# A change to a kernel

A Trainium2 kernel in raw Bass. Each change is traced through the code before it is run; then its result is given, and at the end why.

## The inputs

From the reference program:

~~~python
kernel_name = 'mk_gnn_preln_d4_gnn_r32_c58b31'
~~~

The reference program's inputs, by name, type and shape:

~~~text
x: float32 [50000, 128]
src: int32 [25000]
dst: int32 [25000]
edge_type_9: int32 [25000]
L0_gnn_W_msg: float32 [128, 128]
L0_gnn_b_msg: float32 [128]
L0_gnn_edge_embed: float32 [9, 128]
L0_gnn_W_ih: float32 [384, 128]
L0_gnn_W_hh: float32 [384, 128]
L0_gnn_b_ih: float32 [384]
L0_gnn_b_hh: float32 [384]
L1_gnn_W: float32 [128, 128]
L1_gnn_virtual_node: float32 [1, 128]
L2_gnn_coeffs_t: float32 [3]
L2_gnn_lin_weight: float32 [3, 128, 128]
L2_gnn_lin_bias: float32 [3, 128]
L2_gnn_att_src: float32 [3, 1, 4, 32]
L2_gnn_att_dst: float32 [3, 1, 4, 32]
L3_gnn_W1_l: float32 [128, 128]
L3_gnn_b1: float32 [128]
L3_gnn_W1_r: float32 [128, 128]
L3_gnn_W2_l: float32 [128, 128]
L3_gnn_b2: float32 [128]
L3_gnn_W2_r: float32 [128, 128]
~~~

## The kernel

This version passes the check below. Parts that the changes do not touch are left out, as marked.

~~~python
import concourse.bass as bass
from concourse import mybir
from concourse.alu_op_type import AluOpType as ALU
from contextlib import ExitStack
F32 = mybir.dt.float32
I32 = mybir.dt.int32
BF16 = mybir.dt.bfloat16
ACT = mybir.ActivationFunctionType
AX_X = mybir.AxisListType.X
P = 128
D = 128
NODES = 50000
# ... lines 13 to 16 left out
GROUP = 4
# ... lines 18 to 36 left out
def held(eng, reg, value):
    if isinstance(value, int):
        return value
    eng.reg_add(reg, value, 0)
    return eng.snap(reg)
def due(value):
    return not isinstance(value, int) or value > 0
# ... lines 44 to 228 left out
def edge_pass(nc, K, tag, table, sums, width, norm, node_stream=None, mean=False, into=False):
# ... lines 230 to 232 left out
    with ExitStack() as st:
# ... lines 234 to 265 left out
        if node_stream == "colsum":
            nr = c.sb(n("node_rn"), [P, PER, GROUP * 2]); nh = c.sb(n("node_h"), [P, PER, GROUP * D])
# ... lines 268 to 274 left out
        if stream:
            @block.sync
            def _(sp):
                rows = rows_by_group(table, D)
                def load(i, m):
# ... lines 280 to 285 left out
                    sp.dma_start(nx[:, m, :], rows[:, bass.ds(q * (GROUP * D), GROUP * D)]).then_inc(s_nx[m], 16)
# ... lines 287 to 293 left out
        def _(pool):
            reg = pool.alloc_register(n("pool_count"))
# ... lines 296 to 298 left out
            def gather_index(i, half):
                a = half * HALF
                pool.tensor_copy(gi[:, a:a + HALF], K["src_idx"][:, bass.ds(i * RING + a, HALF)]).then_inc(s_gi, 1)
            def gather(i, k):
# ... lines 303 to 306 left out
                idx_count = held(pool, reg, i * 2 + k // HALF + 1)
                pool.wait_ge(s_start, 1)
                pool.wait_ge(s_gi, idx_count)
                if due(count):
                    count = held(pool, reg, count)
# ... lines 312 to 320 left out
            def body(i):
                last = isinstance(i, int) and i == STEPS - 1
                for k in range(RING):
                    if k % HALF == 0:
# ... lines 325 to 333 left out
                        pool.tensor_copy(si[:, k:k + HALF],
                                         idx[:, bass.ds(i * RING + k, HALF)]).then_inc(s_si, 1)
                    if not last:
                        gather(i + 1, k)
                    idx_count = held(pool, reg, i * 2 + k // HALF + 1)
# ... lines 339 to 342 left out
                    run_count = held(pool, reg, i * RING + k + 1)
# ... lines 344 to 347 left out
                    if into:
                        if k >= HALF or due(i):
                            turn = held(pool, reg, sc0 + (i * 16 + 16 if k >= HALF else i * 16))
# ... lines 351 to 367 left out
        def _(v):
            reg = v.alloc_register(n("vector_count"))
# ... lines 370 to 374 left out
            def node_group(i, m):
# ... lines 376 to 380 left out
                count = held(v, reg, q + 1)
# ... lines 382 to 387 left out
                v.tensor_copy(K["node_mv"][:, bass.ds(q * (2 * GROUP), 2 * GROUP)], nmv[:, m, :]).then_inc(s_nu, 1)
            def body(i):
                for half in (0, 1):
                    a = half * HALF
                    u = i * 2 + half
                    if norm:
# ... lines 394 to 397 left out
                        count = held(v, reg, u + 1)
# ... lines 399 to 411 left out
                    for k in range(a, a + HALF):
# ... lines 413 to 421 left out
                        same = K["same"][:, bass.ds(col, 1)]
# ... lines 423 to 425 left out
                        if onehot:
                            if due(col):
                                v.wait_ge(s_hot, col)
                            v.scalar_tensor_tensor(run[:, k, D:width], prev[:, D:width], same,
                                                   K["onehot"][:, bass.ds(col, 1), :].rearrange("p a t -> p (a t)"),
                                                   ALU.mult, ALU.add).then_inc(s_hot, 1)
                        if mean:
# ... lines 433 to 435 left out
                            v.tensor_scalar(res[:, k, :], run[:, k, :], K["inv_edge"][:, bass.ds(col, 1)], None,
                                            ALU.mult).then_inc(s_res, 1)
                        if node_stream == "colsum":
                            if due(col):
                                v.wait_ge(s_ac, col)
                            v.scalar_tensor_tensor(acc[:], h[:, k, :], K["valid"][:, bass.ds(col, 1)], acc[:],
# ... lines 442 to 460 left out
        if norm:
            @block.scalar
            def _(act):
                reg = act.alloc_register(n("act_count"))
                def node_group(i, m):
# ... lines 466 to 469 left out
                    act.copy(nr[:, m, :], K["node_rn"][:, bass.ds(q * (2 * GROUP), 2 * GROUP)]).then_inc(s_nr, 1)
# ... lines 471 to 526 left out
def finish_stats(nc, K, tag):
    with ExitStack() as st:
        c = Ctx(nc, st)
        sd = c.sb(f"{tag}_sd", [P, TILES])
        s_sd = c.sem(f"{tag}_sd_done"); s_v = c.sem(f"{tag}_rstd_done")
        block = c.phase()
        mv = K["node_mv"][:].rearrange("p (j t) -> p j t", t=2)
        rn = K["node_rn"][:].rearrange("p (j t) -> p j t", t=2)
        @block.scalar
        def _(act):
            act.activation(sd[:], mv[:, :, 1], ACT.Sqrt, bias=K["eps"][:, 0:1]).then_inc(s_sd, 1)
        @block.vector
        def _(v):
            v.wait_ge(s_sd, 1)
            v.reciprocal(rn[:, :, 0], sd[:]).then_inc(s_v, 1)
            v.wait_ge(s_v, 1)
            v.scalar_tensor_tensor(rn[:, :, 1], mv[:, :, 0], -1.0, rn[:, :, 0], ALU.mult, ALU.mult)
def gru_nodes(nc, K, x_in, x_out):
    with ExitStack() as st:
        c = Ctx(nc, st)
        x = c.sb("gru_x", [P, GROUP, GROUP * D]); ag = c.sb("gru_sum", [P, GROUP, GROUP, WIDE])
        rn = c.sb("gru_rn", [P, GROUP, 2 * GROUP])
        hn = c.sb("gru_hn", [P, 2, GROUP * D]); hT = c.sb("gru_hT", [P, 2, GROUP * D])
        aT = c.sb("gru_aT", [P, 2, GROUP * D]); cT = c.sb("gru_cT", [STACK, 2, GROUP * D], BF16)
        cb = c.sb("gru_counts", [P, 2, GROUP, STACK], BF16); ident_b = c.sb("gru_ident", [P, P], BF16)
        r = c.sb("gru_r", [P, 2, GROUP * D]); z = c.sb("gru_z", [P, 2, GROUP * D])
        t = c.sb("gru_t", [P, 2, GROUP * D]); u = c.sb("gru_u", [P, 2, GROUP * D])
        nn = c.sb("gru_n", [P, 2, GROUP * D]); d = c.sb("gru_d", [P, 2, GROUP * D])
        e = c.sb("gru_e", [P, 2, GROUP * D]); hw = c.sb("gru_new", [P, 2, GROUP * D])
        xo = c.sb("gru_xo", [P, GROUP, GROUP * D])
        bs = c.sb("gru_bn", [P, GROUP, GROUP, 6]); mv = c.sb("gru_mv", [P, GROUP, 2 * GROUP])
        pA, pB, pO, pR, pZ, pI, pH = (c.ps(f"gru_p{k}", [P, GROUP * D]) for k in "ABORZIH")
        pC = c.ps("gru_pC", [STACK, GROUP * D], BF16)
        s_x = [c.sem(f"gru_x_in{k}") for k in range(GROUP)]
        s_a = [c.sem(f"gru_sum_in{k}") for k in range(GROUP)]
        s_o = [c.sem(f"gru_out{k}") for k in range(GROUP)]
        s_rn = c.sem("gru_rn_done"); s_hn = c.sem("gru_hn_done"); s_ta = c.sem("gru_h_transposed")
        s_tb = c.sem("gru_sum_transposed"); s_tc = c.sem("gru_counts_transposed")
        s_hT = c.sem("gru_hT_done"); s_aT = c.sem("gru_aT_done"); s_cT = c.sem("gru_cT_done")
        s_hi = c.sem("gru_counts_high"); s_lo = c.sem("gru_counts_low")
        s_gr = c.sem("gru_gate_r"); s_gh = c.sem("gru_gate_h"); s_gi = c.sem("gru_gate_i"); s_gz = c.sem("gru_gate_z")
        s_r = c.sem("gru_r_done"); s_z = c.sem("gru_z_done"); s_t = c.sem("gru_t_done"); s_u = c.sem("gru_u_done")
        s_n = c.sem("gru_n_done"); s_d = c.sem("gru_d_done"); s_e = c.sem("gru_e_done"); s_h = c.sem("gru_new_done")
        s_to = c.sem("gru_new_transposed"); s_xo = c.sem("gru_xo_done"); s_bn = c.sem("gru_bn_done")
        s_mv = c.sem("gru_mv_done"); s_st = c.sem("gru_stats_done")
        s_k = c.sem("gru_const")
        zero = c.sb("gru_zero", [P, GROUP * D]); s_zero = c.sem("gru_zero_ready"); s_clr = c.sem("gru_cleared")
        block = c.phase()
        xr, ar, xw = rows_by_group(x_in, D), rows_by_group(K["ag_wide"], WIDE), rows_by_group(x_out, D)
        clear = rows_by_group(K["ag"], D)
        W = GROUP * D
        @block.sync
        def _(sp):
            def store(q, k):
                sp.wait_ge(s_xo, q + 1)
                sp.dma_start(xw[:, bass.ds(q * W, W)], xo[:, k, :]).then_inc(s_o[k], 16)
            def body(i):
                for k in range(GROUP):
                    q = i * GROUP + k
                    if due(q - GROUP + 1):
                        sp.wait_ge(s_xo, q - GROUP + 1)
                        sp.wait_ge(s_hn, q - GROUP + 1)
                    sp.dma_start(x[:, k, :], xr[:, bass.ds(q * W, W)]).then_inc(s_x[k], 16)
                    if due(q - GROUP + 1):
                        sp.wait_ge(s_tb, q - GROUP + 1)
                        sp.wait_ge(s_lo, q - GROUP + 1)
                    sp.dma_start(ag[:, k, :, :], ar[:, bass.ds(q * (GROUP * WIDE), GROUP * WIDE)]
                                 .rearrange("p (j w) -> p j w", w=WIDE)).then_inc(s_a[k], 16)
                    if not due(q):
                        sp.wait_ge(s_zero, 1)
                    sp.dma_start(clear[:, bass.ds(q * W, W)], zero[:]).then_inc(s_clr, 16)
                    if due(q - 2):
                        store(q - 3, (k - 3) % GROUP)
            looped(sp, body, GROUPS // GROUP)
            for q in range(GROUPS - 3, GROUPS):
                store(q, q % GROUP)
            for k in range(GROUP):
                sp.wait_ge(s_o[k], 16 * (GROUPS // GROUP))
            sp.wait_ge(s_clr, 16 * GROUPS)
        @block.gpsimd
# ... lines 607 to 616 stand in the diff
                if due(q - 1):
                    n3 = held(pool, reg, q - 1)
                    pool.wait_ge(s_k, 1)
                    pool.wait_ge(s_ta, n3)
                for j in range(GROUP):
                    ins = pool.tensor_scalar(hn[:, k % 2, j * D:(j + 1) * D], x[:, k, j * D:(j + 1) * D],
                                             rn[:, k, 2 * j:2 * j + 1], rn[:, k, 2 * j + 1:2 * j + 2],
                                             ALU.mult, ALU.add)
                ins.then_inc(s_hn, 1)
            def mix(q, b):
                pool.wait_ge(s_n, q + 1)
                pool.tensor_tensor(d[:, b, :], hT[:, b, :], nn[:, b, :], ALU.subtract).then_inc(s_d, 1)
                pool.wait_ge(s_d, q + 1)
                pool.wait_ge(s_z, q + 1)
                if due(q - 1):
                    pool.wait_ge(s_h, q - 1)
                pool.tensor_tensor(e[:, b, :], d[:, b, :], z[:, b, :], ALU.mult).then_inc(s_e, 1)
            def body(i):
                for k in range(GROUP):
                    q = i * GROUP + k
                    normalise(i, q, k)
                    if due(q - 1):
                        mix(q - 2, k % 2)
            looped(pool, body, GROUPS // GROUP)
            mix(GROUPS - 2, 0)
            mix(GROUPS - 1, 1)
        @block.scalar
        def _(act):
            def gates(q, b):
                act.wait_ge(s_gr, q + 1)
                act.activation(r[:, b, :], pR[:], ACT.Sigmoid, bias=K["b_rz"][:, 0:1]).then_inc(s_r, 1)
                act.wait_ge(s_u, q + 1)
                if due(q - 1):
                    act.wait_ge(s_h, q - 1)
                act.activation(nn[:, b, :], u[:, b, :], ACT.Tanh, bias=K["b_n"][:, 0:1]).then_inc(s_n, 1)
                act.wait_ge(s_gz, q + 1)
                if due(q - 1):
                    act.wait_ge(s_e, q - 1)
                act.activation(z[:, b, :], pZ[:], ACT.Sigmoid, bias=K["b_rz"][:, 1:2]).then_inc(s_z, 1)
            def copies(q, b):
                act.wait_ge(s_tb, q + 1)
                if due(q - 1):
                    act.wait_ge(s_gz, q - 1)
                act.activation(aT[:, b, :], pB[:], ACT.Identity).then_inc(s_aT, 1)
                act.wait_ge(s_ta, q + 1)
                if due(q - 1):
                    act.wait_ge(s_d, q - 1)
                act.activation(hT[:, b, :], pA[:], ACT.Relu).then_inc(s_hT, 1)
            def body(i):
                for k in range(GROUP):
                    q = i * GROUP + k
                    copies(q, k % 2)
                    if due(q):
                        gates(q - 1, (k - 1) % 2)
            looped(act, body, GROUPS // GROUP)
            gates(GROUPS - 1, 1)
        @block.vector
        def _(v):
            reg = v.alloc_register("gru_vector")
            v.tensor_copy(ident_b[:], K["ident"][:]).then_inc(s_k, 1)
            v.memset(zero[:], 0.0).then_inc(s_zero, 1)
            def split(i, q, k):
                counts = ag[:, k, :, D:WIDE].unsqueeze(2).to_broadcast([P, GROUP, SPLIT, SLOTS])
                high, low = (cb[:, k % 2, :, a:a + STACK // 2].rearrange("p j (n t) -> p j n t", t=SLOTS)
                             for a in (0, STACK // 2))
                v.wait_ge(s_a[k], i * 16 + 16)
                if due(q - 1):
                    v.wait_ge(s_tc, q - 1)
                v.tensor_copy(high, counts).then_inc(s_hi, 1)
                v.wait_ge(s_hi, q + 1)
                v.tensor_tensor(low, counts, high, ALU.subtract).then_inc(s_lo, 1)
            def new(q, b):
                v.wait_ge(s_e, q + 1)
                if due(q - 1):
                    v.wait_ge(s_to, q - 1)
                v.tensor_tensor(hw[:, b, :], e[:, b, :], nn[:, b, :], ALU.add).then_inc(s_h, 1)
            def copy_counts(q, b):
                v.wait_ge(s_tc, q + 1)
                if due(q - 1):
                    v.wait_ge(s_gz, q - 1)
# ... lines 697 to 711 left out
            def stats(q, k):
# ... lines 713 to 716 left out
                count = held(v, reg, q + 1)
                v.wait_ge(s_k, 1)
# ... lines 719 to 723 left out
                v.tensor_copy(K["node_mv"][:, bass.ds(q * (2 * GROUP), 2 * GROUP)], mv[:, k, :]).then_inc(s_st, 1)
# ... lines 725 to 747 left out
        def _(pe):
# ... lines 749 to 766 left out
                    pe.wait_ge(s_xo, q)
                for j in range(GROUP):
                    ins = pe.transpose(pO[:, j * D:(j + 1) * D], hw[:, b, j * D:(j + 1) * D], ident[:])
                ins.then_inc(s_to, 1)
            def gates(q, b, more=True):
                pe.wait_ge(s_aT, q + 1)
                pe.wait_ge(s_cT, q + 1)
                pe.wait_ge(s_hT, q + 1)
                for p, g, parts, done, free in ((pR, 0, "hic", s_gr, s_r), (pH, 2, "h", s_gh, s_t),
                                                (pI, 2, "ic", s_gi, s_u), (pZ, 1, "hic", s_gz, s_z)):
                    if due(q):
                        pe.wait_ge(free, q)
                    for part in parts:
                        w, rhs = {"h": (K["w_hh"], hT), "i": (K["w_in"], aT), "c": (K["emb_in"], cT)}[part]
                        ins = pe.matmul(p[:], w[:, g * D:(g + 1) * D], rhs[:, b, :],
                                        start=(part == parts[0]), stop=(part == parts[-1]))
                    ins.then_inc(done, 1)
                    if p is pR and more:
                        turn_counts(q + 1, 1 - b)
                    if p is pH and due(q):
                        back(q - 1, 1 - b)
            def turn_rows(q, b):
                pe.wait_ge(s_hn, q + 1)
                if due(q):
                    pe.wait_ge(s_hT, q)
                for j in range(GROUP):
                    ins = pe.transpose(pA[:, j * D:(j + 1) * D], hn[:, b, j * D:(j + 1) * D], ident[:])
                ins.then_inc(s_ta, 1)
            def body(i):
                for k in range(GROUP):
                    q = i * GROUP + k
                    turn_sums(i, q, k)
                    turn_rows(q, k % 2)
                    if due(q):
                        gates(q - 1, (k - 1) % 2)
                    else:
                        turn_counts(q, k % 2)
            looped(pe, body, GROUPS // GROUP)
            gates(GROUPS - 1, 1, more=False)
            back(GROUPS - 1, 1)
def gin_nodes(nc, K, x_in, x_out):
    with ExitStack() as st:
        c = Ctx(nc, st)
        W = GROUP * D
        x = c.sb("gin_x", [P, GROUP, W]); ag = c.sb("gin_sum", [P, GROUP, W])
        rn = c.sb("gin_rn", [P, GROUP, 2 * GROUP]); hn = c.sb("gin_hn", [P, 2, W]); tr = c.sb("gin_t", [P, 2, W])
        tT = c.sb("gin_tT", [P, 2, W]); xo = c.sb("gin_xo", [P, GROUP, W])
        bs = c.sb("gin_bn", [P, 2, GROUP, 6]); mv = c.sb("gin_mv", [P, 2, GROUP, 2])
        sd = c.sb("gin_sd", [P, 2, GROUP]); rs = c.sb("gin_rs", [P, 2, GROUP]); nm = c.sb("gin_nm", [P, 2, GROUP])
        h2 = c.sb("gin_h2", [P, 2, W]); h2T = c.sb("gin_h2T", [P, 2, W])
        xt = c.sb("gin_xt", [P, GROUP, GROUP, XT_W]); ad = c.sb("gin_ad", [P, GROUP, GROUP, HEADS])
        pA = [c.ps(f"gin_pA{b}", [P, W]) for b in range(2)]; pB = [c.ps(f"gin_pB{b}", [P, W]) for b in range(2)]
        pC = [c.ps(f"gin_pC{b}", [P, W]) for b in range(2)]; pD = [c.ps(f"gin_pD{b}", [P, 2, XT_W]) for b in range(2)]
        s_x = [c.sem(f"gin_x_in{k}") for k in range(GROUP)]; s_a = [c.sem(f"gin_sum_in{k}") for k in range(GROUP)]
        s_o = [c.sem(f"gin_x_out{k}") for k in range(GROUP)]; s_xs = [c.sem(f"gin_xt_out{k}") for k in range(GROUP)]
        s_as = [c.sem(f"gin_ad_out{k}") for k in range(GROUP)]
        s_k = c.sem("gin_const"); s_rn = c.sem("gin_rn_done"); s_hn = c.sem("gin_hn_done"); s_tr = c.sem("gin_t_done")
        s_ta = c.sem("gin_t_turned"); s_tT = c.sem("gin_tT_done"); s_mb = c.sem("gin_product"); s_xo = c.sem("gin_xo_done")
        s_bn = c.sem("gin_bn_done"); s_mv = c.sem("gin_mv_done"); s_sd = c.sem("gin_sd_done"); s_rs = c.sem("gin_rs_done")
        s_nm = c.sem("gin_nm_done"); s_h2 = c.sem("gin_h2_done"); s_tc = c.sem("gin_h2_turned")
        s_h2T = c.sem("gin_h2T_done"); s_md = c.sem("gin_xt_product"); s_xt = c.sem("gin_xt_done"); s_ad = c.sem("gin_ad_done")
        block = c.phase()
        xr, ar, xw = rows_by_group(x_in, D), rows_by_group(K["ag"], D), rows_by_group(x_out, D)
        xtw, adw = rows_by_group(K["xt"], XT_W), rows_by_group(K["ad"], HEADS)
        N = GROUPS // GROUP
        @block.sync
        def _(sp):
            def body(i):
                for k in range(GROUP):
                    q = i * GROUP + k
                    if due(q - GROUP + 1):
                        sp.wait_ge(s_xo, q - GROUP + 1)
                    sp.dma_start(x[:, k, :], xr[:, bass.ds(q * W, W)]).then_inc(s_x[k], 16)
                    sp.dma_start(ag[:, k, :], ar[:, bass.ds(q * W, W)]).then_inc(s_a[k], 16)
            looped(sp, body, N)
            for k in range(GROUP):
                sp.wait_ge(s_o[k], 16 * N)
                sp.wait_ge(s_xs[k], 16 * N)
                sp.wait_ge(s_as[k], 16 * N)
        @block.gpsimd
# ... lines 847 to 856 stand in the diff
                if due(q - 1):
                    n3 = held(pool, reg, q - 1)
                    pool.wait_ge(s_k, 1)
                    pool.wait_ge(s_tr, n3)
                for j in range(GROUP):
                    ins = pool.tensor_scalar(hn[:, k % 2, j * D:(j + 1) * D], x[:, k, j * D:(j + 1) * D],
                                             rn[:, k, 2 * j:2 * j + 1], rn[:, k, 2 * j + 1:2 * j + 2],
                                             ALU.mult, ALU.add)
                ins.then_inc(s_hn, 1)
            def normalise_new(q, k):
                b = k % 2
                n1 = held(pool, reg, q + 1)
                pool.wait_ge(s_k, 1)
                pool.wait_ge(s_nm, n1)
                if due(q - 1):
                    n2 = held(pool, reg, q - 1)
                    pool.wait_ge(s_k, 1)
                    pool.wait_ge(s_tc, n2)
                for j in range(GROUP):
                    ins = pool.tensor_scalar(h2[:, b, j * D:(j + 1) * D], xo[:, k, j * D:(j + 1) * D],
                                             rs[:, b, j:j + 1], nm[:, b, j:j + 1], ALU.mult, ALU.add)
                ins.then_inc(s_h2, 1)
            def body(i):
                for k in range(GROUP):
                    q = i * GROUP + k
                    normalise(i, q, k)
                    if due(q - 1):
                        normalise_new(q - 2, (k - 2) % GROUP)
            looped(pool, body, N)
            normalise_new(GROUPS - 2, GROUP - 2)
            normalise_new(GROUPS - 1, GROUP - 1)
        @block.scalar
        def _(act):
            def turned(q, b):
                act.wait_ge(s_ta, q + 1)
                act.activation(tT[:, b, :], pA[b][:], ACT.Identity, bias=K["v_col"][:, 0:1]).then_inc(s_tT, 1)
            def deviation(q, b):
                act.wait_ge(s_mv, q + 1)
                if due(q - 1):
                    act.wait_ge(s_rs, q - 1)
                act.activation(sd[:, b, :], mv[:, b, :, 1], ACT.Sqrt, bias=K["eps"][:, 0:1]).then_inc(s_sd, 1)
            def turned_new(q, b):
                act.wait_ge(s_tc, q + 1)
                act.activation(h2T[:, b, :], pC[b][:], ACT.Relu).then_inc(s_h2T, 1)
            def rows(q, k, stored):
                act.wait_ge(s_md, q + 1)
                if due(stored):
                    act.wait_ge(s_xs[k], stored)
                    act.wait_ge(s_as[k], stored)
                act.activation(xt[:, k, 0:2, :], pD[0][:], ACT.Identity)
                act.activation(xt[:, k, 2:4, :], pD[1][:], ACT.Identity).then_inc(s_xt, 1)
                act.wait_ge(s_xt, q + 1)
                act.copy(ad[:, k, :, :], xt[:, k, :, D + HEADS:XT_W]).then_inc(s_ad, 1)
            def store_x(q, k):
                act.wait_ge(s_xo, q + 1)
                act.dma_start(xw[:, bass.ds(q * W, W)], xo[:, k, :]).then_inc(s_o[k], 16)
            def store_xt(q, k):
                act.wait_ge(s_ad, q + 1)
                act.dma_start(xtw[:, bass.ds(q * (GROUP * XT_W), GROUP * XT_W)].rearrange("p (j w) -> p j w", w=XT_W),
                             xt[:, k, :, :]).then_inc(s_xs[k], 16)
                act.dma_start(adw[:, bass.ds(q * (GROUP * HEADS), GROUP * HEADS)].rearrange("p (j w) -> p j w", w=HEADS),
                             ad[:, k, :, :]).then_inc(s_as[k], 16)
            def body(i):
                for k in range(GROUP):
                    q = i * GROUP + k
                    turned(q, k % 2)
                    if due(q):
                        deviation(q - 1, (k - 1) % 2)
                    if due(q - 2):
                        turned_new(q - 3, (k - 3) % 2)
                    if due(q - 3):
                        rows(q - 4, k, (i - 1) * 16)
                    if due(q - 1):
                        store_x(q - 2, (k - 2) % GROUP)
                    if due(q - 4):
                        store_xt(q - 5, (k - 5) % GROUP)
            looped(act, body, N, peel=2)
            deviation(GROUPS - 1, 1)
            rows(GROUPS - 4, 0, (N - 1) * 16)
            store_xt(GROUPS - 5, GROUP - 1)
# ... lines 937 to 944 left out
        def _(v):
            reg = v.alloc_register("gin_vector")
            v.memset(sd[:], 1.0).then_inc(s_k, 1)
            def add_sums(i, q, k):
                v.wait_ge(s_hn, q + 1)
# ... lines 950 to 960 left out
            def stats(q, k):
# ... lines 962 to 968 left out
                count = held(v, reg, q + 1)
                v.wait_ge(s_k, 1)
# ... lines 971 to 1044 left out
def gat_gather(nc, K, G):
    at = earlier(K, gathered=16 * STEPS, scattered=16 * STEPS)
    g0, sc0 = at["gathered"], at["scattered"]
    with ExitStack() as st:
# ... lines 1049 to 1056 left out
        def _(pool):
            reg = pool.alloc_register("gat_pool")
            pool.memset(a[:], 0.0).then_inc(s_start, 1)
            pool.wait_ge(s_start, 1)
            def body(i):
                for k in range(RING):
                    if k % HALF == 0:
# ... lines 1064 to 1068 left out
                        pool.tensor_copy(gi[:, k:k + HALF], K["src_idx"][:, bass.ds(i * RING + k, HALF)]).then_inc(s_gi, 1)
                        pool.tensor_copy(di[:, k:k + HALF], K["dst_row"][:, bass.ds(i * RING + k, HALF)]).then_inc(s_di, 1)
                    n = held(pool, reg, i * 2 + k // HALF + 1)
# ... lines 1072 to 1074 left out
                    if due(i):
                        n = held(pool, reg, i * RING - RING + k + 1)
# ... lines 1077 to 1085 left out
        def _(act):
            def body(i):
                for k in range(RING):
                    act.wait_ge(s_start, 1)
                    act.wait_ge(s_g[k], g0 + i * 16 + 16)
                    act.copy(G["rows"][:, bass.ds(i * RING + k, 1), :].rearrange("p a w -> p (a w)"),
# ... lines 1092 to 1094 left out
        def _(v):
            def body(i):
                for k in range(RING):
                    v.wait_ge(s_g[k], g0 + i * 16 + 16)
                    v.wait_ge(s_a[k], sc0 + i * 16 + 16)
                    v.tensor_tensor(G["alpha"][:, bass.ds(i * RING + k, 1), :].rearrange("p a w -> p (a w)"),
# ... lines 1101 to 1137 left out
def gat_sum(nc, K, G, x):
    at = earlier(K, scattered=16 * STEPS, fix_written=16)
    sc0 = at["scattered"]
    with ExitStack() as st:
# ... lines 1142 to 1163 left out
        def _(pool):
            reg = pool.alloc_register("gsum_pool")
            def body(i):
                for k in range(RING):
                    if k % HALF == 0:
# ... lines 1169 to 1172 left out
                        pool.tensor_copy(si[:, k:k + HALF],
                                         K["add_idx_whole"][:, bass.ds(i * RING + k, HALF)]).then_inc(s_si, 1)
                    count = held(pool, reg, i * 2 + k // HALF + 1)
                    pool.wait_ge(s_clear, 2)
                    pool.wait_ge(s_si, count)
                    count = held(pool, reg, i * RING + k + 1)
                    pool.wait_ge(s_clear, 2)
                    pool.wait_ge(s_res, count)
                    if k >= HALF or due(i):
                        turn = held(pool, reg, sc0 + (i * 16 + 16 if k >= HALF else i * 16))
# ... lines 1183 to 1199 left out
        def _(v):
# ... lines 1201 to 1203 left out
            def body(i):
                if due(i):
                    v.wait_ge(s_run, i * RING)
                rows = G["rows"][:, bass.ds(i * RING, RING), 0:D].rearrange("p c (h e) -> p c h e", h=HEADS)
                w = G["weight"][:, bass.ds(i * RING, RING), :].unsqueeze(3).to_broadcast([P, RING, HEADS, HD])
                v.tensor_tensor(wr[:].rearrange("p c (h e) -> p c h e", h=HEADS), rows, w, ALU.mult).then_inc(s_w, 1)
                v.wait_ge(s_w, i + 1)
                for k in range(RING):
                    col = i * RING + k
                    rescale = G["rescale"][:, bass.ds(col, 1), :].rearrange("p a h -> p (a h)")
                    rden = G["alpha"][:, bass.ds(col, 1), :].rearrange("p a h -> p (a h)")
# ... lines 1215 to 1218 left out
                    if due(col):
                        v.wait_ge(s_hd, col)
                        v.scalar_tensor_tensor(hd[:], run[:, (k - 1) % RING, :], K["head_end"][:, bass.ds(col - 1, 1)],
# ... lines 1222 to 1239 left out
            step(v.tensor_reduce(mt[:], cm[:], AX_X, ALU.max))
            step(v.tensor_tensor(mt[:], mt[:], G["head_top"][:], ALU.max))
            v.tensor_copy(mb[:], mt[:].unsqueeze(2).to_broadcast([P, HEADS, P])).then_inc(s_mb, 1)
            step(v.tensor_tensor(hs[:], G["head_top"][:], mt[:], ALU.subtract))
            v.wait_ge(s_pm, 1)
            for h in range(HEADS):
                ins = v.tensor_scalar(dd[:, h, :], pm[:, h, :], G["tail_top"][:, h:h + 1], 0.0, ALU.subtract, ALU.max)
            ins.then_inc(s_dd, 1)
            v.wait_ge(s_ex, 2)
            v.tensor_tensor(ge[:], ge[:], K["carry_qp"][:].unsqueeze(1).to_broadcast([P, HEADS, P]), ALU.mult).then_inc(s_ge, 1)
            step(v.tensor_tensor(heads(num[:, 0:D]), heads(hd[:]), spread(hs[:]), ALU.mult))
            step(v.tensor_tensor(num[:, D:D + HEADS], G["head_den"][:], hs[:], ALU.mult))
            v.wait_ge(s_pc, 1)
            step(v.tensor_tensor(num[:], num[:], pc[:], ALU.add))
            step(v.tensor_scalar(rd[:], num[:, D:D + HEADS], 1e-16, None, ALU.add))
            step(v.reciprocal(rd[:], rd[:]))
            v.tensor_tensor(heads(fixed[:]), heads(num[:, 0:D]), spread(rd[:]), ALU.mult).then_inc(s_fd, 1)
        @block.tensor
        def _(pe):
            pe.wait_ge(s_tb, 1)
            for h in range(HEADS):
                ins = pe.transpose(pt[:, h, :], tb[:, h, :], K["ident"][:])
            ins.then_inc(s_pt, 1)
            pe.wait_ge(s_mb, 1)
            for h in range(HEADS):
                ins = pe.transpose(pm[:, h, :], mb[:, h, :], K["ident"][:])
            ins.then_inc(s_pm, 1)
            pe.wait_ge(s_ge, 1)
            for h in range(HEADS):
                pe.matmul(pc[:, h * HD:(h + 1) * HD], ge[:, h, :], run[:, RING - 1, h * HD:(h + 1) * HD],
                          start=True, stop=True)
                ins = pe.matmul(pc[:, D + h:D + h + 1], ge[:, h, :], G["tail_den"][:, h:h + 1],
                                start=True, stop=True)
            ins.then_inc(s_pc, 1)
def sage_first(nc, K, x_in, u_out, y_out):
    with ExitStack() as st:
        c = Ctx(nc, st)
        W = GROUP * D
        x = c.sb("s1_x", [P, GROUP, W]); ag = c.sb("s1_sum", [P, GROUP, W]); rn = c.sb("s1_rn", [P, GROUP, 2 * GROUP])
        hn = c.sb("s1_hn", [P, 2, W]); hT = c.sb("s1_hT", [P, 2, W])
        aT = c.sb("s1_aT", [P, 2, W]); hA = c.sb("s1_h1", [P, 2, W]); xb = c.sb("s1_xb", [P, GROUP, W])
        uo = c.sb("s1_u", [P, GROUP, W]); yo = c.sb("s1_y", [P, GROUP, W])
        pA = c.ps("s1_pA", [P, W]); pB = c.ps("s1_pB", [P, W]); pC = c.ps("s1_pC", [P, W])
        pU = [c.ps(f"s1_pU{b}", [P, W]) for b in range(2)]; pY = [c.ps(f"s1_pY{b}", [P, W]) for b in range(2)]
        s_x = [c.sem(f"s1_x_in{k}") for k in range(GROUP)]; s_a = [c.sem(f"s1_sum_in{k}") for k in range(GROUP)]
        s_uo = [c.sem(f"s1_u_out{k}") for k in range(GROUP)]; s_yo = [c.sem(f"s1_y_out{k}") for k in range(GROUP)]
        s_k = c.sem("s1_const"); s_rn = c.sem("s1_rn_done"); s_hn = c.sem("s1_hn_done"); s_xb = c.sem("s1_xb_done")
        s_ta = c.sem("s1_h_turned"); s_tb = c.sem("s1_mean_turned"); s_hT = c.sem("s1_hT_done")
        s_aT = c.sem("s1_aT_done"); s_mc = c.sem("s1_product"); s_hA = c.sem("s1_h1_done"); s_md = c.sem("s1_product2")
        s_u = c.sem("s1_u_done"); s_y = c.sem("s1_y_done")
        block = c.phase()
        xr, ar = rows_by_group(x_in, D), rows_by_group(K["ag"], D)
        uw, yw = rows_by_group(u_out, D), rows_by_group(y_out, D)
        N = GROUPS // GROUP
        @block.sync
        def _(sp):
            def store(q, k):
                sp.wait_ge(s_u, q + 1)
                sp.dma_start(uw[:, bass.ds(q * W, W)], uo[:, k, :]).then_inc(s_uo[k], 16)
                sp.wait_ge(s_y, q + 1)
                sp.dma_start(yw[:, bass.ds(q * W, W)], yo[:, k, :]).then_inc(s_yo[k], 16)
            def body(i):
                for k in range(GROUP):
                    q = i * GROUP + k
                    if due(q - GROUP + 1):
                        sp.wait_ge(s_xb, q - GROUP + 1)
                        sp.wait_ge(s_tb, q - GROUP + 1)
                    sp.dma_start(x[:, k, :], xr[:, bass.ds(q * W, W)]).then_inc(s_x[k], 16)
                    sp.dma_start(ag[:, k, :], ar[:, bass.ds(q * W, W)]).then_inc(s_a[k], 16)
                    if due(q - 2):
                        store(q - 3, (k - 3) % GROUP)
            looped(sp, body, N)
            for q in range(GROUPS - 3, GROUPS):
                store(q, q % GROUP)
            for k in range(GROUP):
                sp.wait_ge(s_uo[k], 16 * N)
                sp.wait_ge(s_yo[k], 16 * N)
        @block.gpsimd
        def _(pool):
            reg = pool.alloc_register("s1_pool")
# ... lines 1320 to 1329 stand in the diff
                    if due(q - 1):
                        n3 = held(pool, reg, q - 1)
                        pool.wait_ge(s_k, 1)
                        pool.wait_ge(s_ta, n3)
                    for j in range(GROUP):
                        ins = pool.tensor_scalar(hn[:, k % 2, j * D:(j + 1) * D], x[:, k, j * D:(j + 1) * D],
                                                 rn[:, k, 2 * j:2 * j + 1], rn[:, k, 2 * j + 1:2 * j + 2],
                                                 ALU.mult, ALU.add)
                    ins.then_inc(s_hn, 1)
                    if due(q - GROUP + 1):
                        pool.wait_ge(s_y, q - GROUP + 1)
                    pool.tensor_tensor(xb[:, k, :].rearrange("p (j d) -> p j d", d=D),
                                       x[:, k, :].rearrange("p (j d) -> p j d", d=D),
                                       K["b2_bc"][:].unsqueeze(1).to_broadcast([P, GROUP, D]), ALU.add).then_inc(s_xb, 1)
            looped(pool, body, N)
        @block.scalar
        def _(act):
            def body(i):
                for k in range(GROUP):
                    q = i * GROUP + k
                    act.wait_ge(s_ta, q + 1)
                    act.activation(hT[:, k % 2, :], pA[:], ACT.Relu).then_inc(s_hT, 1)
                    if due(q):
                        copy_u(q - 1, (k - 1) % GROUP, (i if k >= 1 else i - 1) * 16)
                    act.wait_ge(s_mc, q + 1)
                    act.activation(hA[:, k % 2, :], pC[:], ACT.Relu, bias=K["b1"][:, 0:1]).then_inc(s_hA, 1)
            def copy_u(q, k, stored):
                act.wait_ge(s_md, q + 1)
                if due(stored):
                    act.wait_ge(s_uo[k], stored)
                act.activation(uo[:, k, :], pU[k % 2][:], ACT.Identity).then_inc(s_u, 1)
            looped(act, body, N, peel=2)
            copy_u(GROUPS - 1, GROUP - 1, (N - 1) * 16)
        @block.vector
        def _(v):
            v.memset(aT[:], 0.0).then_inc(s_k, 1)
            v.wait_ge(s_k, 1)
            def add(q, k, stored):
                v.wait_ge(s_md, q + 1)
                v.wait_ge(s_xb, q + 1)
                if due(stored):
                    v.wait_ge(s_yo[k], stored)
                v.tensor_tensor(yo[:, k, :], pY[k % 2][:], xb[:, k, :], ALU.add).then_inc(s_y, 1)
            def body(i):
                for k in range(GROUP):
                    q = i * GROUP + k
                    v.wait_ge(s_tb, q + 1)
                    v.tensor_copy(aT[:, k % 2, :], pB[:]).then_inc(s_aT, 1)
                    if due(q):
                        add(q - 1, (k - 1) % GROUP, (i if k >= 1 else i - 1) * 16)
            looped(v, body, N, peel=2)
            add(GROUPS - 1, GROUP - 1, (N - 1) * 16)
        @block.tensor
        def _(pe):
            def second(q, k):
                pe.wait_ge(s_hA, q + 1)
                if due(q - 1):
                    pe.wait_ge(s_u, q - 1)
                    pe.wait_ge(s_y, q - 1)
                for bank, w in ((pU, 0), (pY, D)):
                    for j in range(GROUP):
                        ins = pe.matmul(bank[k % 2][:, j * D:(j + 1) * D], hA[:, k % 2, j * D:(j + 1) * D],
                                        K["w2lr"][:, w:w + D], start=True, stop=True)
                ins.then_inc(s_md, 1)
            def body(i):
                for k in range(GROUP):
                    q = i * GROUP + k
                    b = k % 2
                    pe.wait_ge(s_hn, q + 1)
                    if due(q):
                        pe.wait_ge(s_hT, q)
                    for j in range(GROUP):
                        ins = pe.transpose(pA[:, j * D:(j + 1) * D], hn[:, b, j * D:(j + 1) * D], K["ident"][:])
                    ins.then_inc(s_ta, 1)
                    pe.wait_ge(s_a[k], i * 16 + 16)
                    if due(q):
                        pe.wait_ge(s_aT, q)
                    for j in range(GROUP):
                        ins = pe.transpose(pB[:, j * D:(j + 1) * D], ag[:, k, j * D:(j + 1) * D], K["ident"][:])
                    ins.then_inc(s_tb, 1)
# ... lines 1410 to 1417 left out
def program(nc, A, out):
    with ExitStack() as st:
        c = Ctx(nc, st)
        K = {"counts": dict(gathered=0, scattered=0, fix_rows=0, fix_written=0)}
        for name, shape in (("ident", [P, P]), ("ones", [P, 1]), ("eps", [P, 1]), ("real", [P, 1]), ("valid", [P, COLS]),
                            ("same", [P, COLS]), ("carry_qp", [P, P]), ("carry_pq", [P, P]),
                            ("node_mv", [P, 2 * TILES]), ("node_rn", [P, 2 * TILES]), ("inv_edge", [P, COLS]), ("inv_head", [P, 1]),
# ... lines 1425 to 1515 left out
~~~

## The check

Each version is built for the chip and then run in the instruction-level simulator with its race detector on. The run must end, and the outputs must be finite and agree with the reference within bounds. A version can fail by a data race, a semaphore race, a deadlock, NaN or inf, wrong values, a read of memory that it has not written, or a refusal by the build. The simulator fills memory that was never written with NaN and refuses most reads of bytes that still belong to an earlier tile.

## Change 1, to the kernel above

~~~diff
--- before.py
+++ after.py
@@ -607,10 +607,12 @@
         def _(pool):
             reg = pool.alloc_register("gru_pool")
             def normalise(i, q, k):
-                pool.tensor_copy(rn[:, k, :], K["node_rn"][:, bass.ds(q * (2 * GROUP), 2 * GROUP)]).then_inc(s_rn, 1)
-                n1 = held(pool, reg, q + 1)
-                pool.wait_ge(s_k, 1)
-                pool.wait_ge(s_rn, n1)
+                if k == 0:
+                    pool.tensor_copy(rn[:].rearrange("p k c -> p (k c)"),
+                                     K["node_rn"][:, bass.ds(i * (2 * GROUP * GROUP), 2 * GROUP * GROUP)]).then_inc(s_rn, 1)
+                    n1 = held(pool, reg, i + 1)
+                    pool.wait_ge(s_k, 1)
+                    pool.wait_ge(s_rn, n1)
                 n2 = held(pool, reg, i * 16 + 16)
                 pool.wait_ge(s_k, 1)
                 pool.wait_ge(s_x[k], n2)
@@ -847,10 +849,12 @@
         def _(pool):
             reg = pool.alloc_register("gin_pool")
             def normalise(i, q, k):
-                pool.tensor_copy(rn[:, k, :], K["node_rn"][:, bass.ds(q * (2 * GROUP), 2 * GROUP)]).then_inc(s_rn, 1)
-                n1 = held(pool, reg, q + 1)
-                pool.wait_ge(s_k, 1)
-                pool.wait_ge(s_rn, n1)
+                if k == 0:
+                    pool.tensor_copy(rn[:].rearrange("p k c -> p (k c)"),
+                                     K["node_rn"][:, bass.ds(i * (2 * GROUP * GROUP), 2 * GROUP * GROUP)]).then_inc(s_rn, 1)
+                    n1 = held(pool, reg, i + 1)
+                    pool.wait_ge(s_k, 1)
+                    pool.wait_ge(s_rn, n1)
                 n2 = held(pool, reg, i * 16 + 16)
                 pool.wait_ge(s_k, 1)
                 pool.wait_ge(s_x[k], n2)
@@ -1320,10 +1324,12 @@
             def body(i):
                 for k in range(GROUP):
                     q = i * GROUP + k
-                    pool.tensor_copy(rn[:, k, :], K["node_rn"][:, bass.ds(q * (2 * GROUP), 2 * GROUP)]).then_inc(s_rn, 1)
-                    n1 = held(pool, reg, q + 1)
-                    pool.wait_ge(s_k, 1)
-                    pool.wait_ge(s_rn, n1)
+                    if k == 0:
+                        pool.tensor_copy(rn[:].rearrange("p k c -> p (k c)"),
+                                         K["node_rn"][:, bass.ds(i * (2 * GROUP * GROUP), 2 * GROUP * GROUP)]).then_inc(s_rn, 1)
+                        n1 = held(pool, reg, i + 1)
+                        pool.wait_ge(s_k, 1)
+                        pool.wait_ge(s_rn, n1)
                     n2 = held(pool, reg, i * 16 + 16)
                     pool.wait_ge(s_k, 1)
                     pool.wait_ge(s_x[k], n2)
~~~

### Trace

1. The diff by hunk.
 - Hunk 1, `gru_nodes`, GpSimd: the per-group copy into `rn[:, k, :]` (8 floats) becomes one copy of 32 floats into all of `rn`, at `k == 0` only. The count on `s_rn` goes from `q + 1` to `i + 1`. The waits on `s_k` and `s_rn` move under the same `if`.
 - Hunk 2, `gin_nodes`, GpSimd: the same edit on `gin_rn`.
 - Hunk 3, `sage_first`, GpSimd: the same edit on `s1_rn`, inline in `body`.

2. Shapes and indices. `rn` is `[P, GROUP, 2 * GROUP]` = [128, 4, 8], and `"p k c -> p (k c)"` gives [128, 32]. The source is `bass.ds(i * 32, 32)`. Trip 0 reads columns 0..31, where the old code read 0..7, 8..15, 16..23 and 24..31. Trip 1 starts at 32, and the old q=4 read at 4*8 = 32. The last trip N-1 ends at 32N = 8*GROUPS. `node_rn` is 2*TILES wide, and four tiles per group make that 8*GROUPS when the groups divide by four. `GROUPS` is set on an unprinted line, but the old last q ended at the same column. Slot k of trip i holds q = 4i + k, so the values are right.

3. Legality. Both operands are SBUF float32 with partitions in dim 0, and a GpSimd `tensor_copy` may take them. No PSUM is involved and no buffer grows.

4. Semaphore counts. `s_rn` gets one increment per trip: trip 0 waits for 1, trip 1 for 2, trip N-1 for N. Only the GpSimd queue raises it and waits on it in the printed lines. `held` rewrites `reg` for n1, then n2, then n3, with the `s_k` wait between as before. For k = 1..3 the queue goes straight to n2. No wait asks for more than is delivered, so no hang comes from here.

5. Read after write. Is `rn[:, 3, :]` complete when k=3 reads it? The wait `pool.wait_ge(s_rn, n1)` at k=0 covers the one instruction that wrote all four slots. The later reads follow that wait in the same queue, so this closes. `node_rn` is filled by an earlier phase for all tiles, so the wider read meets written bytes.

6. Write after read, old code. Before the copy into slot k at q, the last reader of that slot was group q-4. In between, the queue waited for `s_rn >= q`, raised by copy(q-1), which was issued after those reads. GpSimd queues are strict FIFO, and the kernel itself relies on ordered completion by attaching only the last `ins.then_inc(s_hn, 1)`. Reader and writer were therefore separated by a wait.

7. Write after read, new code, in `gru_nodes`. At q=4 (i=1, k=0) the copy overwrites slots 0..3. Slot 3 was read by the `tensor_scalar` calls of q=3. Between them runs `mix(1, 1)`: it issues `d`, raises `s_d`, and executes `pool.wait_ge(s_d, 2)`. That `d` instruction follows the q=3 reads in the same queue, so its completion stands behind them. At every later trip `mix(q-3)` does the same. GRU is closed by `pool.wait_ge(s_d, q + 1)`.

8. The same in `gin_nodes`. At q=4, between normalise(3) and the new copy runs `normalise_new(1, 1)`. Its waits are `s_nm >= 2`, and `due(q - 1)` is false for q=1. At q=8 it is `normalise_new(5, ...)`, with `s_nm >= 6` and `s_tc >= 4`. Neither is raised by GpSimd. Whether `s_nm` for group q-3 implies `s_hn` for group q-1 depends on the order in the Vector body, which is left out. GIN stays undecided.

9. The same in `sage_first`. At q=3: `s_x[3] >= 16`, then `s_ta >= 2`, then four `tensor_scalar` reading `rn[:, 3, ...]` and raising `s_hn` to 4. Next is `due(q - GROUP + 1)` = due(0), false, and the `xb` instruction raises `s_xb`. At q=4 the copy over all 32 columns is issued at once, with no wait before it. The newest evidence the queue holds is `s_ta >= 2`, so the transposes of group 1 are done and, through `pe.wait_ge(s_hn, q + 1)`, the `hn` of group 1. Nothing says the reads of group 2 (slot 2) or group 3 (slot 3) have ended.

10. A middle trip, q=8: at q=7 the waits are `s_ta >= 6` (group 5 finished) and `s_y >= 4`. `s_y` reaches 4 with group 3's add. Neither reaches group 6 or 7. The copy at q=8 overwrites slots 2 and 3 with their readers unconfirmed. The last trip, q = GROUPS-4, has the same shape.

11. Does queue order alone excuse this? The Trainium skill's GPSIMD page says completion does not hold back the next Pool instruction, while each core finishes its own share before starting the next. The partitions here match, so silicon would probably read the old values. The race detector is another matter, and the Trainium skill does not say how it treats a write after a same-queue read. The kernel's habits point one way: `sage_first` waits on `s_k` after `v.memset(aT[:], 0.0)` before the same engine rewrites `aT`, and `gat_sum` waits `s_run, i * RING` before rewriting `wr`. These fit a rule that overlapping accesses need a wait even within one engine, though they do not prove it.

12. Other effects of the removed waits. `hn` is guarded by `s_ta` or `s_tr`, `xb` by `s_y`, and `x` by `s_x[k]` with `s_xb`, with `s_xo`, or with both `s_xo` and `s_hn`. None used `s_rn`.

13. Weighing. Values, counts, bounds and first reads hold. The one weak access is the trip-start copy over `rn` slots 2 and 3 in `sage_first`, possibly in `gin_nodes` too, just after same-engine reads with the separating `s_rn` waits gone. The likeliest failure is a reported data race there. If same-queue write-after-read is accepted, the version should pass.

Verdict before the run: it fails with a data race (chance of passing: 42 in 100).

### Result

The version failed with a data race.

~~~text
RaceCondition: Single-core race (core 0)
WRITE(gin_rn) without proper synchronization with prior op READ(gin_rn) which is Pool instruction #1550, but this WRITE is only synchronized with Pool instructions through #1545.
Prior Instruction I-5739 :  PL TensorScalarPtr wait:S[gin_t_done]>=2 out=[dt.float32@gin_hn_set+512:[[1024, 128], [1, 128]]] in=[dt.float32@gin_x_set+1536:[[2048, 128], [1, 128]], dt.float32@gin_rn_set+24:[[32, 128], [1, 1]], dt.float32@gin_rn_set+25:[[32, 128], [1, 1]]] op0=AluOpType.mult reverse0=False op1=AluOpType.add reverse1=False apply_transpose=False is_tensor_scalar_addr=False is_scalar_tensor_tensor=False is_tensor_tensor_scan=False negate_second_output=False 
Current Instruction I-5754 :  PL TensorCopy out=[dt.float32@gin_rn_set:[[32, 128], [1, 32]]] in=[dt.float32@node_rn_set:R[Pool_tmp_5759][[800, 128], [1, 32]]]  update:S[gin_rn_done]++1
~~~

## Trying a fix

The message names `gin_nodes`. The prior read, Pool #1550, takes `gin_rn` columns 24 and 25 after a wait for `gin_t_done` >= 2: slot 3, `j` = 0, so `normalise` at q=3. The current write is the 32-column copy of q=4, while Pool is synchronized only through #1545. Between them `normalise_new(1, 1)` waits for `s_nm` >= 2, which does not cover that read. The copy formerly touched slot 0 only, and per-group `s_rn` waits covered its old readers. Widening it to `rn[:]` under `k == 0` set off the fault. Before each later copy, a repair needs proof that the previous trip's reads ended; `s_hn` >= q gives it. `sage_first` has the same gap. In `gru_nodes`, `mix` already waits on `s_d` after those reads.

~~~diff
--- before.py
+++ after.py
@@ -851,4 +851,8 @@
             def normalise(i, q, k):
                 if k == 0:
+                    if due(q):
+                        n0 = held(pool, reg, q)
+                        pool.wait_ge(s_k, 1)
+                        pool.wait_ge(s_hn, n0)
                     pool.tensor_copy(rn[:].rearrange("p k c -> p (k c)"),
                                      K["node_rn"][:, bass.ds(i * (2 * GROUP * GROUP), 2 * GROUP * GROUP)]).then_inc(s_rn, 1)
@@ -1326,4 +1330,8 @@
                     q = i * GROUP + k
                     if k == 0:
+                        if due(q):
+                            n0 = held(pool, reg, q)
+                            pool.wait_ge(s_k, 1)
+                            pool.wait_ge(s_hn, n0)
                         pool.tensor_copy(rn[:].rearrange("p k c -> p (k c)"),
                                          K["node_rn"][:, bass.ds(i * (2 * GROUP * GROUP), 2 * GROUP * GROUP)]).then_inc(s_rn, 1)
~~~

At q=4 the wait asks for `s_hn` >= 4, raised by the last `tensor_scalar` of q=3 in the same queue, so all readers of the old slots stand behind it. Later trips repeat this. The count is always already issued, so no deadlock arises, and `held` is used before `n1` rewrites `reg`. No buffer grows. The remaining risk is a left-out line that relied on the removed `s_rn` waits, or another access that the first race hid. Chance of passing: 90 in 100.

The patched version passed the check.

The run confirms that the `s_hn` wait gives the missing order in `gin_nodes`, and that its count does not block; the patched version was not run on a chip. The patch supplies the wait that the race detector asks for and keeps the merged copies; on a chip the order within each core already kept these reads before the copy, as the next section says. The message itself shows that the waits of `normalise_new` left the read uncovered: Pool was synchronized only through #1545. Why they reach no further rests partly on left-out Vector lines. The `sage_first` hunk was not tested alone.

## Why change 1 failed

The rule, as the message bears out: a write by one Pool compute instruction over bytes that an earlier Pool compute instruction read needs a wait or an explicit drain proving that read complete. Before the change, the wait on the previous group's copy, issued after the slot's last reads, gave that proof.

Only the checker objects. All operands start at partition 0, and the Trainium skill's GPSIMD page has a core finish its share before it starts the next instruction.

The trace in hindsight. Steps 9 and 10 decided it: a trip-start copy over slots whose same-queue readers no wait has confirmed. They placed it in `sage_first`; the message names the function that step 8 left undecided, because the Vector body is partly left out. The race in `sage_first` is likely but was not shown by a run, and the patched version waits there as well. In `gru_nodes` step 7 found the order already present, and the patched version passes with those lines untouched.

Step 11 guessed at the checker's rule from the kernel's habits; the message settles it: a Pool write after a Pool read is checked. Step 2's bound is settled too: the row stride of `node_rn` is 800 = 25 * 32.

To carry over. When several per-slot copies merge into one copy per trip, list the waits that went with the removed copies, and check that some wait or explicit drain on the same Pool queue still proves the last read of every slot complete, because this race detector does not accept queue order for a write by one Pool compute instruction after a read by another.
